# A change to a kernel

A Trainium2 kernel in raw Bass. Each change is traced through the code before it is run; then its result is given, and at the end why.

## The inputs

The reference program's inputs, by name, type and shape:

~~~text
r_dense_x: float32 [1024, 13]
r_discrete_x: int32 [1024, 26]
L0_rec_lin_emb: float32 [26, 100000, 1]
L0_rec_emb_W: float32 [26, 100000, 16]
L0_rec_dense_W: float32 [13, 1]
L0_rec_dense_b: float32 [1]
L0_rec_W1: float32 [429, 1024]
L0_rec_b1: float32 [1024]
L0_rec_bn1_g: float32 [1024]
L0_rec_bn1_b: float32 [1024]
L0_rec_W2: float32 [1024, 512]
L0_rec_b2: float32 [512]
L0_rec_bn2_g: float32 [512]
L0_rec_bn2_b: float32 [512]
L0_rec_W3: float32 [512, 256]
L0_rec_b3: float32 [256]
L0_rec_bn3_g: float32 [256]
L0_rec_bn3_b: float32 [256]
L0_rec_Wout: float32 [256, 1]
L0_rec_bout: float32 [1]
L0_rec_dense_proj: float32 [13, 16]
L0_rec_cin_W0: float32 [128, 39, 39]
L0_rec_cin_W1: float32 [128, 128, 39]
L0_rec_cin_W2: float32 [128, 128, 39]
L0_rec_cin_out_W: float32 [384, 1]
L0_rec_cin_out_b: float32 [1]
~~~

## The kernel

This version passes the check below. Parts that the changes do not touch are left out, as marked.

~~~python
import concourse.bass as bass
from concourse import mybir
from contextlib import ExitStack
import math
P = 128
B = 1024
NS = 26
ND = 13
N = NS + ND
D = 16
V = 100000
F = 128
NT = B // P
NPAIR = NT // 2
DG = 4
NG = D // DG
CW = DG * P
NCH = 2 * NG
ROT = 21
RPT = 3
KT = ROT // RPT
KR = RPT * N
KQ = 2 * N
SLOT = N + 1
XR = 2 * SLOT + 1
EW = SLOT * D
DIN = NS * D + ND
H1, H2, H3 = 1024, 512, 256
K0, K1, K2, K3 = 4, H1 // P, H2 // P, H3 // P
KLAST = DIN - (K0 - 1) * P
PW = 2 * P
ROWS = [K1, K1, K1, K2, K2, K2, K3, K3, K3, 3, K3]
AT = [sum(ROWS[:i]) for i in range(len(ROWS) + 1)]
NPRM = AT[-1]
# ... lines 35 to 41 stand in the diff
          W3, b3, g3, be3, Wout, bout, dense_proj, cin_W0, cin_W1, cin_W2, cin_out_W, cin_out_b,
          consts, out):
    fp32 = mybir.dt.float32
    fr = mybir.dt.float32r
    i32 = mybir.dt.int32
    ALU = mybir.AluOpType
    ACT = mybir.ActivationFunctionType
    AX = mybir.AxisListType
    emb_rows = emb_W.rearrange("f v d -> (f v) d")
    lin_rows = lin_emb.rearrange("f v d -> (f v) d")
    with ExitStack() as ctx:
        def sb(name, shape, dt=fp32):
            return ctx.enter_context(nc.sbuf_tensor(name, shape, dt))
        def pb(name, shape, dt=fp32):
            return ctx.enter_context(nc.psum_tensor(name, shape, dt))
# ... lines 57 to 62 stand in the diff
        scale = sb("scale", [P, K1 + K2 + K3])
        shift = sb("shift", [P, K1 + K2 + K3])
        scalars = sb("scalars", [P, 3])
# ... lines 66 to 82 stand in the diff
        dns = sb("dns", [P, NT, ND])
        L = sb("L", [P, 2, NS])
# ... lines 85 to 97 stand in the diff
        res = sb("res", [P, NT])
        with ExitStack() as early:
            def eb(name, shape, dt=fp32):
                return early.enter_context(nc.sbuf_tensor(name, shape, dt))
# ... lines 102 to 108 stand in the diff
        QL = [sb(f"QL{s}", [KR, CW], fr) for s in range(RING)]
        with ExitStack() as early:
            raw = eb("raw", [P, 2 * F * N])
        w2raw, w1raw = raw[:, 0:F * N], raw[:, F * N:2 * F * N]
        at1, at2 = K0 * H1, K0 * H1 + K2 * H3
        d1raw, d3raw, d2raw = raw[:, 0:at1], raw[:, at1:at2], raw[:, at2:at2 + K1 * H2]
        x1 = sb("x1", [P, CW])
        A1 = sb("A1", [P, K1, PW])
        A1H = sb("A1H", [P, K1, PW], fr)
        A1L = sb("A1L", [P, K1, PW], fr)
        A2, A2H, A2L = A1[:, 0:K2, :], A1H[:, 0:K2, :], A1L[:, 0:K2, :]
        A3 = sb("A3", [P, K3, NPAIR, PW])
        red = sb("red", [P, NT, P])
        redc = sb("redc", [P, P])
        psS = [pb(f"psS{s}", [P, 512]) for s in range(2)]
        psR = [pb(f"psR{s}", [P, 512]) for s in range(2)]
        psA = [pb(f"psA{s}", [P, 512]) for s in range(2)]
        psB = [pb(f"psB{s}", [P, 512]) for s in range(2)]
        idx_in = sem("idx_in")
        w2_in = sem("w2_in")
        w1_in = sem("w1_in")
        w0_in = sem("w0_in")
        prm_in = sem("prm_in")
        cst_in = sem("cst_in")
        small_in = sem("small_in")
        d1_in = sem("d1_in")
        d2_in = sem("d2_in")
        d3_in = sem("d3_in")
        emb_in = [sem(f"emb_in{p}") for p in range(2)]
        lin_in = sem("lin_in")
        out_st = sem("out_st")
        pool_step = sem("pool_step")
        pool_go = sem("pool_go")
        lin_done = sem("lin_done")
        ones_set = sem("ones_set")
        prm_ps = sem("prm_ps")
# ... lines 145 to 150 stand in the diff
        t_sb = sem("t_sb")
        sym_step = sem("sym_step")
        rotw_done = sem("rotw_done")
        rt_ps = sem("rt_ps")
        rt_hi = sem("rt_hi")
        rt_lo = sem("rt_lo")
        sel_done = sem("sel_done")
        wh_done = sem("wh_done")
        wl_done = sem("wl_done")
        prod_done = sem("prod_done")
        hi_done = sem("hi_done")
        lo_done = sem("lo_done")
        st_full = sem("st_full")
        st_free = sem("st_free")
        rot_full = sem("rot_full")
        mul_done = sem("mul_done")
        qh_done = sem("qh_done")
        ql_done = sem("ql_done")
        acc_done = sem("acc_done")
        x1_done = sem("x1_done")
# ... lines 171 to 176 stand in the diff
        fin_sb = sem("fin_sb")
# ... lines 178 to 205 stand in the diff
                         W3.rearrange("(k p) n -> p k n", p=P)).then_inc(d3_in, 16)
            sp.wait_ge(fin_sb, 1)
            sp.dma_start(out.rearrange("(p t) o -> p (t o)", t=NT), res[:, :]).then_inc(out_st, 16)
            sp.wait_ge(out_st, 16)
        @block.gpsimd
        def _(pool):
            def gather(dst, idx_col, rows, f, done):
                pool.indirect_dma_start(dst, None, rows, bass.IndirectOffsetOnAxis(ap=idx_col, axis=0),
                                        element_offset=f * V * rows.shape[1]).then_inc(done, 16)
            def gather_lin(dst):
                for p in range(2):
                    for f in range(NS):
                        gather(dst[:, p, f:f + 1], idx_lin[:, p, f:f + 1], lin_rows, f, lin_in)
            def gather_emb_next(i, copied):
                for p in range(2):
                    pool.wait_ge(emb_in[p], 16 * NS * i + 16 * NS)
                nc.gpsimd.tensor_copy(idx_emb[:, :, :], idx[:, bass.ds(2 * i + 2, 2), :]).then_inc(pool_step, 1)
                pool.wait_ge(pool_step, copied)
                for p in range(2):
                    pool.wait_ge(lo_done, 2 * i + p + 1)
                    pool.wait_ge(st_free, emptied(i, "dn", p))
# ... lines 227 to 238 left out
            with pool.Fori(1, NPAIR - 1) as i:
                gather_emb_next(i, 3 * i + 1)
                pool.wait_ge(lin_in, 2 * 16 * NS * i)
                nc.gpsimd.tensor_copy(lin[:, bass.ds(i - 1, 1), :, :].rearrange("p a t f -> p (a t) f"),
                                      L[:, :, :]).then_inc(pool_step, 1)
                nc.gpsimd.tensor_copy(idx_lin[:, :, :], idx[:, bass.ds(2 * i, 2), :]).then_inc(pool_step, 1)
                pool.wait_ge(pool_step, 3 * i + 3)
                pool.sem_inc(pool_go, 1)
                gather_lin(L)
            pool.wait_ge(lin_in, 2 * 16 * NS * (NPAIR - 1))
            nc.gpsimd.tensor_copy(lin[:, NPAIR - 2, :, :], L[:, :, :]).then_inc(lin_done, 1)
            nc.gpsimd.tensor_copy(idx_lin[:, :, :], idx[:, 2 * NPAIR - 2:2 * NPAIR, :]).then_inc(pool_step, 1)
            pool.wait_ge(pool_step, 3 * (NPAIR - 1) + 1)
            gather_lin(lin[:, NPAIR - 1, :, :])
# ... lines 253 to 288 stand in the diff
            def x_transpose(i, c):
                p, g = c // NG % 2, c % NG
                if g == 0:
# ... lines 292 to 298 stand in the diff
                for k in range(K0):
                    last = nc.tensor.transpose(ps[:, k * P:(k + 1) * P], E[t % 2][:, k * P:(k + 1) * P], ident[:, :])
                last.then_inc(st_full, 1)
            def x_copies(i, c):
                pe.wait_ge(st_free, emptied(i, "xt", c))
                ps = stage_bank(i, "x3", c)
                mm(ps[0:KR, :], sel[:, KT, :], XT[c % 2][:, :], start=True, stop=True).then_inc(st_full, 1)
            def rotate(i, c, k):
                r = KT * c + k
                if k == 0:
                    pe.wait_ge(st_free, emptied(i, "xt", c))
                if r >= 2:
                    pe.wait_ge(mul_done, KT * NCH * i + r - 1)
                mm(psR[r % 2][0:KR, :], sel[:, k, :], XT[c % 2][:, :], start=True, stop=True).then_inc(rot_full, 1)
            def products(i, c, k):
                pe.wait_ge(ql_done, KT * (NCH * i + c) + k + 1)
                ka = KQ if k == KT - 1 else KR
                q = (KT * c + k) % RING
                h, l = QH[q][:, :], QL[q][:, :]
                first, lastk = k == 0, k == KT - 1
                mm(psA[c % 2][:, :], AH[0:ka, k, :], h[0:ka, :], start=first, stop=False)
                mm(psA[c % 2][:, :], AH[0:ka, k, :], l[0:ka, :], start=False, stop=False)
                mm(psA[c % 2][:, :], AL[0:ka, k, :], h[0:ka, :], start=False, stop=lastk)
                mm(psB[c % 2][:, :], BH[:, k, :], h, start=first, stop=False)
                mm(psB[c % 2][:, :], BH[:, k, :], l, start=False, stop=False)
# ... lines 324 to 417 stand in the diff
                act.wait_ge(mul_done, KT * NCH * i + r + 1)
                copy(QH[r % RING][:, :], Q[r % 4][:, :]).then_inc(qh_done, 1)
            def empty_xt(i, c):
                copy(XT[c % 2][:, :], full(i, "xt", c)[0:XR, :]).then_inc(st_free, 1)
            def empty_x3(i, c):
                copy(X3[c % 2][:, :], full(i, "x3", c)[0:KR, :]).then_inc(st_free, 1)
# ... lines 424 to 457 stand in the diff
            act.wait_ge(d2_in, 16)
            copy(W2H[:, :, :].rearrange("p k n -> p (k n)"), d2raw).then_inc(wh_done, 1)
            act.wait_ge(d3_in, 16)
            copy(W3H[:, :, :].rearrange("p k n -> p (k n)"), d3raw).then_inc(wh_done, 1)
# ... lines 462 to 527 stand in the diff
                nc.vector.tensor_scalar(scale[:, o:o + m], prm[:, AT[3 * l + 1]:AT[3 * l + 2]], RSQ, None,
                                        ALU.mult).then_inc(aff, 1)
# ... lines 530 to 545 stand in the diff
                nc.vector.tensor_copy(E[p][:, NS * D:DIN], x)
                tt(E[p][:, (NS + 1) * D:].rearrange("b (j d) -> b j d", d=D),
                   dns[:, bass.ds(2 * i + t, 1), :].rearrange("b a j -> b j a").broadcast_to([P, ND, D]),
                   proj[:, :, :], ALU.mult).then_inc(prod_done, 1)
            def split_low(i, t):
# ... lines 551 to 557 stand in the diff
                    dve.wait_ge(st_free, emptied(i, "x3", c))
                if r >= 4:
                    dve.wait_ge(ql_done, KT * NCH * i + r - 3)
                dve.wait_ge(rot_full, KT * NCH * i + r + 1)
                tt(Q[r % 4][:, :], psR[r % 2][0:KR, :], X3[c % 2][:, :], ALU.mult).then_inc(mul_done, 1)
            def subtract(i, c, k):
                r = KT * c + k
                dve.wait_ge(qh_done, KT * NCH * i + r + 1)
                tt(QL[r % RING][:, :], Q[r % 4][:, :], QH[r % RING][:, :].bitcast(fp32),
                   ALU.subtract).then_inc(ql_done, 1)
            def chunk_products(i, c, between):
                for k in range(KT):
                    multiply(i, c, k)
                    if k:
                        subtract(i, c, k - 1)
                    between(k)
                subtract(i, c, KT - 1)
            def chunk_sum(i, c):
                dve.wait_ge(x1_done, NCH * i + c + 1)
                nc.vector.scalar_tensor_tensor(x1[:, :], psB[c % 2][:, :], prm[:, CW0:CW0 + 1], x1[:, :],
                                               ALU.add, ALU.mult).then_inc(xy_done, 1)
                dve.wait_ge(xy_done, NCH * i + c + 1)
                total = red[:, bass.ds(2 * i + c // NG, 1), :].rearrange("c a b -> c (a b)")
                part = total if c % NG == 0 else redc[:, :]
                nc.vector.tensor_reduce(part, x1[:, :].rearrange("c (d b) -> c b d", d=DG), AX.X,
                                        ALU.add).then_inc(red_done, 1)
                if c % NG:
# ... lines 585 to 602 stand in the diff
            tt(W1L[0:KLAST, K0 - 1, :], d1raw[0:KLAST, (K0 - 1) * H1:K0 * H1],
               W1H[0:KLAST, K0 - 1, :].bitcast(fp32), ALU.subtract).then_inc(wl_done, 1)
            dve.wait_ge(wh_done, 2)
            tt(W2L[:, :, :].rearrange("p k n -> p (k n)"), d2raw,
               W2H[:, :, :].rearrange("p k n -> p (k n)").bitcast(fp32), ALU.subtract).then_inc(wl_done, 1)
            dve.wait_ge(wh_done, 3)
            tt(W3L[:, :, :].rearrange("p k n -> p (k n)"), d3raw,
               W3H[:, :, :].rearrange("p k n -> p (k n)").bitcast(fp32), ALU.subtract).then_inc(wl_done, 1)
            def pair(i, final):
                for c in range(NCH):
                    t = (c + 3) // NG
# ... lines 614 to 624 stand in the diff
            pair(NPAIR - 1, True)
            dve.wait_ge(lin_done, 1)
            dve.wait_ge(lin_in, 2 * 16 * NS * NPAIR)
            nc.vector.tensor_reduce(lsum[:, :], lin[:, :, :, :].rearrange("b q t f -> b (q t) f"), AX.X,
                                    ALU.add).then_inc(aff, 1)
            tt(dlin[:, :, :], dns[:, :, :], dW[:, :].rearrange("b (a j) -> b a j", a=1).broadcast_to([P, NT, ND]),
               ALU.mult).then_inc(aff, 1)
            nc.vector.tensor_reduce(bias[:, :], scalars[:, :], AX.X, ALU.add).then_inc(aff, 1)
            dve.wait_ge(aff, steps + 3)
            nc.vector.tensor_reduce(dsum[:, :], dlin[:, :, :], AX.X, ALU.add).then_inc(aff, 1)
            dve.wait_ge(aff, steps + 4)
# ... lines 636 to 643 stand in the diff
    slot = [f if f < NS else f + 1 for f in range(N)]
    for k in range(KT + 1):
        for j in range(RPT):
            for i in range(N):
                col = k * KR + j * N + i
                rot = RPT * k + j
                if k < KT and rot == ROT - 1:
                    c[XR - 1, col] = 1.0
                    continue
                f = slot[(i + rot) % N] if k < KT else slot[i]
                c[f, col] = c[SLOT + f, col] = 1.0
    c[:, SELW:] = np.eye(P, dtype=np.float32)
# ... lines 656 to 675 left out
~~~

## The check

Each version is built for the chip and then run in the instruction-level simulator with its race detector on. The run must end, and the outputs must be finite and agree with the reference within bounds. A version can fail by a data race, a semaphore race, a deadlock, NaN or inf, wrong values, a read of memory that it has not written, or a refusal by the build. The simulator fills memory that was never written with NaN and refuses most reads of bytes that still belong to an earlier tile.

## Change 1, to the kernel above

~~~diff
--- before.py
+++ after.py
@@ -35,7 +35,15 @@
 CW0, CW1, CW2, WO = AT[9], AT[9] + 1, AT[9] + 2, AT[10]
 RSQ = 1.0 / math.sqrt(1.0 + 1e-5)
 RING = 8
-LAYER_AFTER = {3: 1, 4: 2, 5: 3}
+MP = N // 3
+PLAN = {(c, 2): ("xt", c + 2) for c in range(NCH)} | {(c, 5): ("x3", c + 2) for c in range(NCH)}
+PLAN |= {(c, 3): ("dn", (c + 2) // NG) for c in (NG - 2, 2 * NG - 2)}
+PLAN |= {(3, 0): ("out", 1, 0), (3, 3): ("out", 1, 1), (3, 4): ("out", 1, 2), (3, 6): ("out", 1, 3),
+         (4, 0): ("out", 1, 4), (4, 3): ("out", 1, 5), (4, 4): ("out", 1, 6), (4, 6): ("out", 1, 7),
+         (5, 6): ("out", 2, 0), (6, 0): ("out", 2, 1), (6, 4): ("out", 2, 2), (6, 6): ("out", 2, 3),
+         (7, 4): ("out", 3, 0), (7, 6): ("out", 3, 1)}
+SPLITS = {(4, 2): (1, 0, K1 // 2), (5, 1): (1, K1 // 2, K1 // 2), (7, 1): (2, 0, K2)}
+SW = N + ROT - 2
 TB = 12
 SELW = (KT + 1) * KR
 def build(nc, dense_x, discrete_x, lin_emb, emb_W, dense_W, dense_b, W1, b1, g1, be1, W2, b2, g2, be2,
@@ -57,6 +65,7 @@
         def sem(name):
             return ctx.enter_context(nc.semaphore(name))
         ident = sb("ident", [P, P])
+        identr = sb("identr", [P, P], fr)
         sel = sb("sel", [XR, KT + 1, KR], fr)
         ones = sb("ones", [P, 1])
         prm = sb("prm", [P, NPRM])
@@ -66,17 +75,26 @@
         bias = sb("bias", [P, 1])
         proj = sb("proj", [P, ND, D])
         dW = sb("dW", [P, ND])
+        cwH = sb("cwH", [P, 2], fr)
+        cwL = sb("cwL", [P, 2], fr)
         Vx = sb("Vx", [P, SLOT])
+        VxH = sb("VxH", [P, SLOT], fr)
+        VxL = sb("VxL", [P, SLOT], fr)
         AH = sb("AH", [KR, KT, P], fr)
         AL = sb("AL", [KR, KT, P], fr)
         BH = sb("BH", [KR, KT, P], fr)
         BL = sb("BL", [KR, KT, P], fr)
+        with ExitStack() as early:
+            C2H, C2L, C1H, C1L = [early.enter_context(nc.sbuf_tensor(name, [P, F * N], fr))
+                                  for name in ("C2H", "C2L", "C1H", "C1L")]
         W1H = sb("W1H", [P, K0, H1], fr)
         W1L = sb("W1L", [P, K0, H1], fr)
         W2H = sb("W2H", [P, K1, H2], fr)
         W2L = sb("W2L", [P, K1, H2], fr)
         W3H = sb("W3H", [P, K2, H3], fr)
         W3L = sb("W3L", [P, K2, H3], fr)
+        A0H = sb("A0H", [P, K0, PW], fr)
+        A0L = sb("A0L", [P, K0, PW], fr)
         idx = sb("idx", [P, NT, NS], i32)
         idx_emb = sb("idx_emb", [P, 2, NS], i32)
         idx_lin = sb("idx_lin", [P, 2, NS], i32)
@@ -85,13 +103,11 @@
         lin = sb("lin", [P, NPAIR, 2, NS])
         dlin = sb("dlin", [P, NT, ND])
         E = [sb(f"E{p}", [P, EW]) for p in range(2)]
-        EE = [sb(f"EE{p}", [P, D, XR]) for p in range(2)]
+        EE = [sb(f"EE{p}", [P, D, XR], fr) for p in range(2)]
         XT = [sb(f"XT{p}", [XR, CW], fr) for p in range(2)]
         X3 = [sb(f"X3{p}", [KR, CW]) for p in range(2)]
         Q = [sb(f"Q{s}", [KR, CW]) for s in range(4)]
         A0 = sb("A0", [P, K0, P])
-        A0H = sb("A0H", [P, K0, PW], fr)
-        A0L = sb("A0L", [P, K0, PW], fr)
         lsum = sb("lsum", [P, NT])
         dsum = sb("dsum", [P, NT])
         base = sb("base", [P, NT])
@@ -102,7 +118,7 @@
             cst = eb("cst", [XR, SELW])
             prm_rows = eb("prm_rows", [NPRM, P])
             T = eb("T", [P, N, SLOT])
-            sym = eb("sym", [P, N, 2 * N])
+            sym = eb("sym", [P, N * (SW + 1)])
             rotw = eb("rotw", [P, ROT, N])
             w0raw = eb("w0raw", [P, N * N])
         QH = [sb(f"QH{s}", [KR, CW], fr) for s in range(RING)]
@@ -145,6 +161,12 @@
         prm_sb = sem("prm_sb")
         aff = sem("aff")
         aff_done = sem("aff_done")
+        c2h_done = sem("c2h_done")
+        c2l_done = sem("c2l_done")
+        c1h_done = sem("c1h_done")
+        c1l_done = sem("c1l_done")
+        vh_done = sem("vh_done")
+        vl_done = sem("vl_done")
         v_ps = sem("v_ps")
         v_sb = sem("v_sb")
         t_ps = sem("t_ps")
@@ -171,6 +193,8 @@
         xy_done = sem("xy_done")
         red_done = sem("red_done")
         tot_done = sem("tot_done")
+        in_h = sem("in_h")
+        in_l = sem("in_l")
         act_h = sem("act_h")
         act_l = sem("act_l")
         fin_ps = sem("fin_ps")
@@ -178,28 +202,35 @@
         block = ctx.enter_context(nc.Block())
         jobs = [("xt", 0), ("dn", 0), ("x3", 0), ("xt", 1), ("x3", 1)]
         before = len(jobs)
-        for c in range(NCH):
-            jobs += [("xt", c + 2)] + [("dn", (c + 2) // NG)] * (c + 2 in (NG, 2 * NG)) + [("x3", c + 2)]
-            if c in LAYER_AFTER:
-                jobs += [("out", LAYER_AFTER[c], m) for m in range((K1, K2, K3)[LAYER_AFTER[c] - 1])]
+        jobs += [PLAN[c, k] for c in range(NCH) for k in range(KT) if (c, k) in PLAN]
         job = {name: n for n, name in enumerate(jobs)}
         STP = len(jobs) - before
-        assert STP % 2 == 0 and all(job[kind, n + m] == job[kind, n] + STP
-                                    for kind, n, m in (("xt", 0, NCH), ("xt", 1, NCH), ("x3", 0, NCH), ("dn", 0, 2)))
+        last_jobs = [x for x in jobs if x[0] == "out" or x[1] < (NCH if x[0] != "dn" else 2)]
+        last_job = {name: n for n, name in enumerate(last_jobs)}
+        assert STP % 2 == 0
+        assert all(job[kind, n + m] - STP <= job[kind, n]
+                   for kind, n, m in (("xt", 0, NCH), ("xt", 1, NCH), ("x3", 0, NCH), ("x3", 1, NCH), ("dn", 0, 2)))
+        def number(i, name):
+            return (last_job if isinstance(i, int) and i == NPAIR - 1 else job)[name]
         def emptied(i, *name):
-            return STP * i + job[name] + 1
+            return STP * i + number(i, name) + 1
         @block.sync
         def _(sp):
             sp.dma_start(idx[:, :, :], discrete_x.rearrange("(p t) f -> p t f", t=NT)).then_inc(idx_in, 16)
-            sp.dma_start(cst[:, :], consts[0:XR, 0:SELW]).then_inc(cst_in, 16)
-            sp.dma_start(ident[:, :], consts[:, SELW:SELW + P]).then_inc(cst_in, 16)
+            sp.dma_start(w0raw[:, :], cin_W0.rearrange("f m n -> f (m n)")).then_inc(w0_in, 16)
             sp.dma_start(w2raw, cin_W2.rearrange("g f m -> g (f m)")).then_inc(w2_in, 16)
             sp.dma_start(w1raw, cin_W1.rearrange("f c n -> f (c n)")).then_inc(w1_in, 16)
-            sp.wait_ge(v_ps, 1)
+            sp.dma_start(dns[:, :, :], dense_x.rearrange("(p t) f -> p t f", t=NT)).then_inc(small_in, 16)
+            sp.dma_start(proj[:, :, :].rearrange("p j d -> p (j d)"),
+                         dense_proj.rearrange("j d -> (j d)").partition_broadcast(P)).then_inc(small_in, 16)
+            sp.dma_start(dW[:, :], dense_W.rearrange("j o -> (j o)").partition_broadcast(P)).then_inc(small_in, 16)
+            for j, src in enumerate((dense_b, bout, cin_out_b)):
+                sp.dma_start(scalars[:, j:j + 1], src.partition_broadcast(P)).then_inc(small_in, 16)
+            sp.wait_ge(c2l_done, 4)
             sp.dma_start(d1raw[:, 0:(K0 - 1) * H1].rearrange("p (k n) -> p k n", n=H1),
                          W1[0:(K0 - 1) * P, :].rearrange("(k p) n -> p k n", p=P)).then_inc(d1_in, 16)
             sp.dma_start(d1raw[0:KLAST, (K0 - 1) * H1:K0 * H1], W1[(K0 - 1) * P:DIN, :]).then_inc(d1_in, 16)
-            sp.wait_ge(t_ps, 1)
+            sp.wait_ge(c1l_done, 3)
             sp.dma_start(d2raw.rearrange("p (k n) -> p k n", n=H2),
                          W2.rearrange("(k p) n -> p k n", p=P)).then_inc(d2_in, 16)
             sp.dma_start(d3raw.rearrange("p (k n) -> p k n", n=H3),
@@ -253,36 +284,39 @@
         @block.tensor
         def _(pe):
             mm = nc.tensor.matmul
-            pe.wait_ge(cst_in, 32)
-            pe.wait_ge(prm_in, 16 * len(ROWS))
-            nc.tensor.transpose(psS[0][:, 0:NPRM], prm_rows[:, :], ident[0:NPRM, 0:NPRM]).then_inc(prm_ps, 1)
-            pe.wait_ge(prm_sb, 1)
-            pe.wait_ge(w2_in, 16)
-            w2v = w2raw.rearrange("g (f m) -> g m f", m=N)
-            for m in range(N):
-                last = mm(psS[1][:, m:m + 1], w2v[:, m, :], prm[:, CW2:CW2 + 1], start=True, stop=True)
-            last.then_inc(v_ps, 1)
-            pe.wait_ge(v_sb, 1)
-            pe.wait_ge(w1_in, 16)
-            w1v = w1raw.rearrange("f (c n) -> f n c", n=N)
-            tb = [psA[0], psB[0], psA[1], psB[1]]
-            for n in range(N):
-                j = n % TB * SLOT
-                last = mm(tb[n // TB][:, j:j + SLOT], w1v[:, n, :], Vx[:, :], start=True, stop=True)
-            last.then_inc(t_ps, 1)
+            rt_banks = [psR[0], psR[1], psA[1], psB[1]]
             def rotations(which):
                 pe.wait_ge(rotw_done, which + 1)
                 for k in range(KT):
                     r = which * KT + k
-                    if r >= 2:
-                        pe.wait_ge(rt_lo, r - 1)
-                    nc.tensor.transpose(psR[r % 2][0:KR, 0:P],
+                    if r >= 4:
+                        pe.wait_ge(rt_lo, r - 3)
+                    nc.tensor.transpose(rt_banks[r % 4][0:KR, 0:P],
                                         rotw[:, RPT * k:RPT * k + RPT, :].rearrange("c r i -> c (r i)"),
                                         ident[:, :]).then_inc(rt_ps, 1)
+            pe.wait_ge(cst_in, 32)
+            pe.wait_ge(prm_in, 16 * len(ROWS))
+            nc.tensor.transpose(psS[0][:, 0:NPRM], prm_rows[:, :], ident[0:NPRM, 0:NPRM]).then_inc(prm_ps, 1)
             rotations(0)
-            rotations(1)
+            c2h, c2l, c1h, c1l = [x[:, :].rearrange("g (f m) -> g m f", m=N) for x in (C2H, C2L, C1H, C1L)]
+            for m in range(N):
+                if m % MP == 0:
+                    pe.wait_ge(c2l_done, m // MP + 2)
+                for w, v, first, last in ((c2h, cwH, True, False), (c2l, cwH, False, False), (c2h, cwL, False, True)):
+                    done = mm(psS[1][:, 2 * m:2 * m + 2], w[:, m, :], v[:, :], start=first, stop=last)
+            done.then_inc(v_ps, 1)
+            pe.wait_ge(vl_done, 1)
+            pe.wait_ge(rt_lo, KT)
+            tb = [psA[0], psB[0], psA[1], psB[1]]
+            for n in range(N):
+                if n % MP == 0:
+                    pe.wait_ge(c1l_done, n // MP + 1)
+                j = n % TB * SLOT
+                for w, v, first, last in ((c1h, VxH, True, False), (c1l, VxH, False, False), (c1h, VxL, False, True)):
+                    done = mm(tb[n // TB][:, j:j + SLOT], w[:, n, :], v[:, :], start=first, stop=last)
+            done.then_inc(t_ps, 1)
             def stage_bank(i, *name):
-                n = job[name]
+                n = number(i, name)
                 if n >= 2:
                     pe.wait_ge(st_free, STP * i + n - 1)
                 return psS[n % 2]
@@ -292,7 +326,8 @@
                     pe.wait_ge(lo_done, 2 * i + c // NG + 1)
                 ps = stage_bank(i, "xt", c)
                 for d in range(DG):
-                    last = nc.tensor.transpose(ps[0:XR, d * P:(d + 1) * P], EE[p][:, g * DG + d, :], ident[:, :])
+                    last = mm(ps[0:XR, d * P:(d + 1) * P], EE[p][:, g * DG + d, :], identr[:, :],
+                              start=True, stop=True)
                 last.then_inc(st_full, 1)
             def dnn_transpose(i, t):
                 ps = stage_bank(i, "dn", t)
@@ -324,94 +359,111 @@
                 last = mm(psB[c % 2][:, :], BL[:, k, :], h, start=False, stop=lastk)
                 if lastk:
                     last.then_inc(acc_done, 1)
-            def layer(i, n):
-                kk, mt = {1: (K0, K1), 2: (K1, K2), 3: (K2, K3)}[n]
+            def outputs(i, n, m):
+                kk = (K0, K1, K2)[n - 1]
                 wh, wl, xh, xl = {1: (W1H, W1L, A0H, A0L), 2: (W2H, W2L, A1H, A1L), 3: (W3H, W3L, A2H, A2L)}[n]
-                pe.wait_ge(wl_done, n)
-                pe.wait_ge(act_l, 4 * i + n + 1)
-                for m in range(mt):
-                    ps = stage_bank(i, "out", n, m)
-                    for k in range(kk):
-                        rows = KLAST if n == 1 and k == K0 - 1 else P
-                        w, v = wh[0:rows, k, m * P:(m + 1) * P], wl[0:rows, k, m * P:(m + 1) * P]
-                        mm(ps[:, 0:PW], w, xh[0:rows, k, :], start=k == 0, stop=False)
-                        mm(ps[:, 0:PW], w, xl[0:rows, k, :], start=False, stop=False)
-                        last = mm(ps[:, 0:PW], v, xh[0:rows, k, :], start=False, stop=k == kk - 1)
-                    last.then_inc(st_full, 1)
-            pe.wait_ge(sel_done, 1)
-            pe.wait_ge(rt_lo, 2 * KT)
+                if m == 0:
+                    pe.wait_ge(wl_done, n)
+                    if n == 1:
+                        pe.wait_ge(in_l, 2 * i + 2)
+                    else:
+                        pe.wait_ge(act_l, 3 * i + n)
+                ps = stage_bank(i, "out", n, m)
+                for k in range(kk):
+                    rows = KLAST if n == 1 and k == K0 - 1 else P
+                    w, v = wh[0:rows, k, m * P:(m + 1) * P], wl[0:rows, k, m * P:(m + 1) * P]
+                    mm(ps[:, 0:PW], w, xh[0:rows, k, :], start=k == 0, stop=False)
+                    mm(ps[:, 0:PW], w, xl[0:rows, k, :], start=False, stop=False)
+                    last = mm(ps[:, 0:PW], v, xh[0:rows, k, :], start=False, stop=k == kk - 1)
+                last.then_inc(st_full, 1)
+            pe.wait_ge(sel_done, 2)
             x_transpose(0, 0)
             dnn_transpose(0, 0)
             x_copies(0, 0)
             x_transpose(0, 1)
             x_copies(0, 1)
+            rotations(1)
+            pe.wait_ge(rt_lo, 2 * KT)
             for k in range(KT):
                 rotate(0, 0, k)
+            run = {"xt": x_transpose, "dn": dnn_transpose, "x3": x_copies, "out": outputs}
             def pair(i, final):
                 for c in range(NCH):
                     for k in range(KT):
                         if not (final and c + 1 == NCH):
                             rotate(i, c + 1, k)
                         products(i, c, k)
-                        if k == 2 and not (final and c + 2 >= NCH):
-                            x_transpose(i, c + 2)
-                            if c + 2 == NG or c + 2 == 2 * NG:
-                                dnn_transpose(i, (c + 2) // NG)
-                        if k == 5 and not (final and c + 2 >= NCH):
-                            x_copies(i, c + 2)
-                    if c in LAYER_AFTER:
-                        layer(i, LAYER_AFTER[c])
+                        what, *which = PLAN.get((c, k), (None,))
+                        if what == "out" or what and not (final and c + 2 >= NCH):
+                            run[what](i, *which)
+                        if final and c + 1 == NCH and k < NT - 2:
+                            if k == 0:
+                                pe.wait_ge(mul_done, KT * NT * NG)
+                            logits(psR[0], k).then_inc(fin_ps, 1)
+            def logits(bank, t):
+                for k in range(K3):
+                    mm(bank[:, t:t + 1], A3[:, k, t // 2, t % 2 * P:(t % 2 + 1) * P],
+                       prm[:, WO + k:WO + k + 1], start=k == 0, stop=False)
+                pe.wait_ge(tot_done, (t + 1) * (NG - 1))
+                return mm(bank[:, t:t + 1], red[:, t, :], ones[:, :], start=False, stop=True)
             with pe.Fori(0, NPAIR - 1) as i:
                 pair(i, False)
             pair(NPAIR - 1, True)
-            pe.wait_ge(tot_done, NT * (NG - 1))
             pe.wait_ge(st_free, emptied(NPAIR - 1, "out", 3, K3 - 1))
-            ps = psR[0]
-            for t in range(NT):
-                mm(ps[:, t:t + 1], red[:, t, :], ones[:, :], start=True, stop=False)
-                for k in range(K3):
-                    last = mm(ps[:, t:t + 1], A3[:, k, t // 2, t % 2 * P:(t % 2 + 1) * P],
-                              prm[:, WO + k:WO + k + 1], start=False, stop=k == K3 - 1)
-            last.then_inc(fin_ps, 1)
+            for t in (NT - 2, NT - 1):
+                logits(psR[1], t).then_inc(fin_ps, 1)
         @block.scalar
         def _(act):
+            act.dma_start(prm_rows[CW0:CW0 + 3, :], cin_out_W.rearrange("(m p) o -> m (p o)", p=P)).then_inc(prm_in, 16)
             rows = [b1, g1, be1, b2, g2, be2, b3, g3, be3]
             for j, src in enumerate(rows):
                 act.dma_start(prm_rows[AT[j]:AT[j + 1], :], src.rearrange("(m p) -> m p", p=P)).then_inc(prm_in, 16)
-            act.dma_start(prm_rows[CW0:CW0 + 3, :], cin_out_W.rearrange("(m p) o -> m (p o)", p=P)).then_inc(prm_in, 16)
             act.dma_start(prm_rows[WO:WO + K3, :], Wout.rearrange("(m p) o -> m (p o)", p=P)).then_inc(prm_in, 16)
-            act.dma_start(w0raw[:, :], cin_W0.rearrange("f m n -> f (m n)")).then_inc(w0_in, 16)
-            act.dma_start(dns[:, :, :], dense_x.rearrange("(p t) f -> p t f", t=NT)).then_inc(small_in, 16)
-            act.dma_start(proj[:, :, :].rearrange("p j d -> p (j d)"),
-                          dense_proj.rearrange("j d -> (j d)").partition_broadcast(P)).then_inc(small_in, 16)
-            act.dma_start(dW[:, :], dense_W.rearrange("j o -> (j o)").partition_broadcast(P)).then_inc(small_in, 16)
-            for j, src in enumerate((dense_b, bout, cin_out_b)):
-                act.dma_start(scalars[:, j:j + 1], src.partition_broadcast(P)).then_inc(small_in, 16)
+            act.dma_start(ident[:, :], consts[:, SELW:SELW + P]).then_inc(cst_in, 16)
+            act.dma_start(cst[:, :], consts[0:XR, 0:SELW]).then_inc(cst_in, 16)
             copy = nc.scalar.copy
             act.wait_ge(cst_in, 32)
+            copy(identr[:, :], ident[:, :]).then_inc(sel_done, 1)
             copy(sel[:, :, :].rearrange("r k m -> r (k m)"), cst[:, :]).then_inc(sel_done, 1)
             act.wait_ge(prm_ps, 1)
             copy(prm[:, :], psS[0][:, 0:NPRM]).then_inc(prm_sb, 1)
+            rt_banks = [psR[0], psR[1], psA[1], psB[1]]
+            def high_rotations(which):
+                for r in range(which * KT, (which + 1) * KT):
+                    act.wait_ge(rt_ps, r + 1)
+                    copy((AH, BH)[which][:, r % KT, :], rt_banks[r % 4][0:KR, 0:P]).then_inc(rt_hi, 1)
+            def high_piece(dst, src, j, done):
+                view = [x.rearrange("g (f m) -> g f m", m=N)[:, :, j * MP:(j + 1) * MP] for x in (dst, src)]
+                copy(*view).then_inc(done, 1)
+            high_rotations(0)
+            act.wait_ge(prm_sb, 1)
+            copy(cwH[:, :], prm[:, CW2:CW2 + 2]).then_inc(c2h_done, 1)
+            act.wait_ge(w2_in, 16)
+            for j in range(3):
+                high_piece(C2H[:, :], w2raw, j, c2h_done)
+            act.wait_ge(w1_in, 16)
+            high_piece(C1H[:, :], w1raw, 0, c1h_done)
             act.wait_ge(v_ps, 1)
-            act.wait_ge(prm_sb, 1)
             copy(Vx[:, N:SLOT], prm[:, CW1:CW1 + 1])
-            copy(Vx[:, 0:N], psS[1][:, 0:N]).then_inc(v_sb, 1)
+            copy(Vx[:, 0:N], psS[1][:, 0:2 * N:2]).then_inc(v_sb, 1)
+            act.wait_ge(v_sb, 1)
+            copy(VxH[:, :], Vx[:, :]).then_inc(vh_done, 1)
+            for j in (1, 2):
+                high_piece(C1H[:, :], w1raw, j, c1h_done)
             act.wait_ge(t_ps, 1)
             for j, ps in enumerate([psA[0], psB[0], psA[1], psB[1]]):
                 n = min(TB, N - j * TB)
                 last = copy(T[:, j * TB:j * TB + n, :].rearrange("c n m -> c (n m)"), ps[:, 0:n * SLOT])
             last.then_inc(t_sb, 1)
-            for r in range(2 * KT):
-                act.wait_ge(rt_ps, r + 1)
-                copy((AH, BH)[r // KT][:, r % KT, :], psR[r % 2][0:KR, 0:P]).then_inc(rt_hi, 1)
             def full(i, *name):
-                act.wait_ge(st_full, STP * i + job[name] + 1)
-                return psS[job[name] % 2]
+                n = number(i, name)
+                act.wait_ge(st_full, STP * i + n + 1)
+                return psS[n % 2]
             def split_high(i, t):
                 p = t % 2
                 act.wait_ge(emb_in[p], 16 * NS * (i + t // 2 + 1))
                 act.wait_ge(prod_done, 2 * i + t + 1)
-                nc.scalar.copy(EE[p][:, :, 0:SLOT].bitcast(fr),
+                nc.scalar.copy(EE[p][:, :, 0:SLOT],
                                E[p][:, :].rearrange("b (n d) -> b d n", d=D)).then_inc(hi_done, 1)
             def round_high(i, c, k):
                 r = KT * c + k
@@ -424,34 +476,37 @@
             def empty_dnn(i, t):
                 ps = full(i, "dn", t)
                 if t:
-                    act.wait_ge(act_l, 4 * i + t)
+                    act.wait_ge(in_l, 2 * i + t)
                 copy(A0[:, :, :].rearrange("a k b -> a (k b)"), ps[:, :]).then_inc(st_free, 1)
             def high_dnn_input(i, t):
                 p = t % 2
                 act.wait_ge(st_free, emptied(i, "dn", t))
-                copy(A0H[:, :, p * P:(p + 1) * P], A0[:, :, :]).then_inc(act_h, 1)
-            def relu(i, n):
-                mt, off = {1: (K1, 0), 2: (K2, K1), 3: (K3, K1 + K2)}[n]
-                for m in range(mt):
-                    ps = full(i, "out", n, m)
-                    dst = {1: lambda: A1[:, m, :], 2: lambda: A2[:, m, :],
-                           3: lambda: A3[:, m, bass.ds(i, 1), :].rearrange("c a b -> c (a b)")}[n]()
-                    nc.scalar.activation(dst, ps[:, 0:PW], ACT.Relu, bias=shift[:, off + m:off + m + 1],
-                                                scale=scale[:, off + m:off + m + 1]).then_inc(st_free, 1)
-                if n < 3:
-                    act.wait_ge(st_free, emptied(i, "out", n, mt - 1))
-                    src, dst = {1: (A1[:, :, :], A1H[:, :, :]), 2: (A2, A2H)}[n]
-                    copy(dst, src).then_inc(act_h, 1)
-            act.wait_ge(ones_set, 1)
+                copy(A0H[:, :, p * P:(p + 1) * P], A0[:, :, :]).then_inc(in_h, 1)
+            def relu(i, n, m):
+                o = (0, K1, K1 + K2)[n - 1] + m
+                if n == 3:
+                    dst = A3[:, m, bass.ds(i, 1), :].rearrange("c a b -> c (a b)")
+                else:
+                    dst = (A1, A2)[n - 1][:, m, :]
+                nc.scalar.activation(dst, full(i, "out", n, m)[:, 0:PW], ACT.Relu, bias=shift[:, o:o + 1],
+                                     scale=scale[:, o:o + 1]).then_inc(st_free, 1)
+            def high_activations(i, n, m0, mt):
+                act.wait_ge(st_free, emptied(i, "out", n, m0 + mt - 1))
+                src, dst = ((A1, A1H), (A2, A2H))[n - 1]
+                copy(dst[:, m0:m0 + mt, :], src[:, m0:m0 + mt, :]).then_inc(act_h, 1)
+            run = {"xt": empty_xt, "dn": empty_dnn, "x3": empty_x3, "out": relu}
+            act.wait_ge(ones_set, 2)
             split_high(0, 0)
             empty_xt(0, 0)
             empty_dnn(0, 0)
             empty_x3(0, 0)
             empty_xt(0, 1)
             empty_x3(0, 1)
-            high_dnn_input(0, 0)
+            high_rotations(1)
             for k in range(KT):
                 round_high(0, 0, k)
+                if k == 2:
+                    high_dnn_input(0, 0)
             act.wait_ge(d1_in, 32)
             copy(W1H[:, 0:K0 - 1, :].rearrange("p k n -> p (k n)"), d1raw[:, 0:(K0 - 1) * H1])
             copy(W1H[0:KLAST, K0 - 1, :], d1raw[0:KLAST, (K0 - 1) * H1:K0 * H1]).then_inc(wh_done, 1)
@@ -462,66 +517,82 @@
             act.wait_ge(aff_done, 1)
             act.wait_ge(wl_done, 3)
             def pair(i, final):
+                def empty(c, k):
+                    what, *which = PLAN.get((c, k), (None,))
+                    if what == "out" or what and not (final and c + 2 >= NCH):
+                        run[what](i, *which)
                 for c in range(NCH):
                     if c + 3 in (NG, 2 * NG) and not (final and c + 3 == 2 * NG):
                         split_high(i, (c + 3) // NG)
                     for k in range(KT):
                         if not (final and c + 1 == NCH):
                             round_high(i, c + 1, k)
-                        if k == 3 and not (final and c + 2 >= NCH):
-                            empty_xt(i, c + 2)
-                            if c + 2 in (NG, 2 * NG):
-                                empty_dnn(i, (c + 2) // NG)
-                        if k == 6 and not (final and c + 2 >= NCH):
-                            empty_x3(i, c + 2)
-                            if c + 2 in (NG, 2 * NG):
-                                high_dnn_input(i, (c + 2) // NG)
+                        if k:
+                            empty(c, k - 1)
+                        if (c, k) in SPLITS:
+                            high_activations(i, *SPLITS[c, k])
+                        if k == 5 and PLAN.get((c, 3), ("",))[0] == "dn" and not (final and c + 2 >= NCH):
+                            high_dnn_input(i, (c + 2) // NG)
                     act.wait_ge(acc_done, NCH * i + c + 1)
                     if final and c + 1 == NCH:
                         act.wait_ge(red_done, NCH * i + c)
                     copy(x1[:, :], psA[c % 2][:, :]).then_inc(x1_done, 1)
-                    if c in LAYER_AFTER:
-                        relu(i, LAYER_AFTER[c])
+                    empty(c, KT - 1)
             with act.Fori(0, NPAIR - 1) as i:
                 pair(i, False)
             pair(NPAIR - 1, True)
         @block.vector
         def _(dve):
             tt = nc.vector.tensor_tensor
-            nc.vector.memset(ones[:, :], 1.0)
+            nc.vector.memset(ones[:, :], 1.0).then_inc(ones_set, 1)
+            dve.wait_ge(ones_set, 1)
             for p in range(2):
                 nc.vector.memset(E[p][:, DIN:SLOT * D - ND * D], 0.0)
-                last = nc.vector.memset(EE[p][:, :, XR - 1:XR], 1.0)
+                last = nc.vector.tensor_copy(EE[p][:, :, XR - 1:XR], ones[:, :].rearrange("p (a b) -> p a b", a=1).broadcast_to([P, D, 1]))
             last.then_inc(ones_set, 1)
             def rotations(which, src):
-                n = 4 * which
-                for h in range(2):
-                    last = tt(sym[:, :, h * N:(h + 1) * N], src, src.rearrange("c m n -> c n m"), ALU.add)
-                last.then_inc(sym_step, 1)
-                dve.wait_ge(sym_step, n + 1)
+                n = 3 * which
                 if which:
                     dve.wait_ge(rt_ps, KT)
-                flat = sym[:, :, :].rearrange("c m n -> c (m n)")
-                for k in range(ROT - 1):
-                    last = nc.vector.tensor_copy(rotw[:, k, :], flat[:, k:k + (2 * N + 1) * (N - 1) + 1:2 * N + 1])
+                view = sym[:, 0:N * SW].rearrange("c (m n) -> c m n", n=SW)
+                turned = src.rearrange("c m n -> c n m")
+                tt(view[:, :, 0:N], src, turned, ALU.add)
+                tt(view[:, :, N:SW], src[:, :, 0:SW - N], turned[:, :, 0:SW - N], ALU.add).then_inc(sym_step, 1)
+                dve.wait_ge(sym_step, n + 1)
+                nc.vector.tensor_copy(rotw[:, 0:ROT - 1, :],
+                                      sym[:, :].rearrange("c (i j) -> c j i", j=SW + 1)[:, 0:ROT - 1, :])
+                if which:
+                    last = nc.vector.tensor_copy(rotw[:, ROT - 1, :], T[:, :, N])
+                else:
+                    last = nc.vector.memset(rotw[:, ROT - 1, :], 0.0)
                 last.then_inc(sym_step, 1)
-                if which:
-                    nc.vector.tensor_copy(rotw[:, ROT - 1, :], T[:, :, N]).then_inc(sym_step, 1)
-                else:
-                    nc.vector.memset(rotw[:, ROT - 1, :], 0.0).then_inc(sym_step, 1)
-                dve.wait_ge(sym_step, n + 3)
-                nc.vector.tensor_scalar(rotw[:, 0, :], rotw[:, 0, :], 0.5, None, ALU.mult).then_inc(sym_step, 1)
-                dve.wait_ge(sym_step, n + 4)
-                nc.vector.tensor_copy(dlin[:, 0, 0:1], ones[:, :]).then_inc(rotw_done, 1)
-            def low_weights(r0, r1):
-                for r in range(r0, r1):
+                dve.wait_ge(sym_step, n + 2)
+                nc.vector.tensor_scalar(rotw[:, 0, :], rotw[:, 0, :], 0.5, None, ALU.mult).then_inc(rotw_done, 1)
+            rt_banks = [psR[0], psR[1], psA[1], psB[1]]
+            def low_rotations(which):
+                lo, hi = ((AL, AH), (BL, BH))[which]
+                for r in range(which * KT, (which + 1) * KT):
                     dve.wait_ge(rt_hi, r + 1)
-                    lo, hi = ((AL, AH), (BL, BH))[r // KT]
-                    tt(lo[:, r % KT, :], psR[r % 2][0:KR, 0:P], hi[:, r % KT, :].bitcast(fp32),
+                    tt(lo[:, r % KT, :], rt_banks[r % 4][0:KR, 0:P], hi[:, r % KT, :].bitcast(fp32),
                        ALU.subtract).then_inc(rt_lo, 1)
+            def low_piece(lo, src, hi, j, done):
+                view = [x.rearrange("g (f m) -> g f m", m=N)[:, :, j * MP:(j + 1) * MP] for x in (lo, src, hi)]
+                tt(view[0], view[1], view[2].bitcast(fp32), ALU.subtract).then_inc(done, 1)
             dve.wait_ge(w0_in, 16)
             rotations(0, w0raw[:, :].rearrange("c (m n) -> c m n", n=N))
-            dve.wait_ge(prm_sb, 1)
+            low_rotations(0)
+            dve.wait_ge(c2h_done, 1)
+            tt(cwL[:, :], prm[:, CW2:CW2 + 2], cwH[:, :].bitcast(fp32), ALU.subtract).then_inc(c2l_done, 1)
+            for j in range(3):
+                dve.wait_ge(c2h_done, j + 2)
+                low_piece(C2L[:, :], w2raw, C2H[:, :], j, c2l_done)
+            dve.wait_ge(c1h_done, 1)
+            low_piece(C1L[:, :], w1raw, C1H[:, :], 0, c1l_done)
+            dve.wait_ge(vh_done, 1)
+            tt(VxL[:, :], Vx[:, :], VxH[:, :].bitcast(fp32), ALU.subtract).then_inc(vl_done, 1)
+            for j in (1, 2):
+                dve.wait_ge(c1h_done, j + 1)
+                low_piece(C1L[:, :], w1raw, C1H[:, :], j, c1l_done)
             o = 0
             steps = 0
             for l, m in enumerate((K1, K2, K3)):
@@ -530,16 +601,10 @@
                 dve.wait_ge(aff, steps + 1)
                 tt(shift[:, o:o + m], prm[:, AT[3 * l]:AT[3 * l + 1]], scale[:, o:o + m], ALU.mult).then_inc(aff, 1)
                 dve.wait_ge(aff, steps + 2)
-                tt(shift[:, o:o + m], shift[:, o:o + m], prm[:, AT[3 * l + 2]:AT[3 * l + 3]],
-                   ALU.add).then_inc(aff, 1)
-                steps += 3
+                last = tt(shift[:, o:o + m], shift[:, o:o + m], prm[:, AT[3 * l + 2]:AT[3 * l + 3]], ALU.add)
+                last.then_inc(aff_done if l == 2 else aff, 1)
+                steps += 3 if l < 2 else 2
                 o += m
-            dve.wait_ge(aff, steps)
-            nc.vector.tensor_copy(dlin[:, 1, 0:1], ones[:, :]).then_inc(aff_done, 1)
-            low_weights(0, KT)
-            dve.wait_ge(t_sb, 1)
-            rotations(1, T[:, :, 0:N])
-            low_weights(KT, 2 * KT)
             def dense_parts(i, t):
                 p = t % 2
                 x = dns[:, bass.ds(2 * i + t, 1), :].rearrange("b a j -> b (a j)")
@@ -551,7 +616,7 @@
                 p = t % 2
                 dve.wait_ge(hi_done, 2 * i + t + 1)
                 tt(EE[p][:, :, SLOT:2 * SLOT], E[p][:, :].rearrange("b (n d) -> b d n", d=D),
-                   EE[p][:, :, 0:SLOT], ALU.subtract).then_inc(lo_done, 1)
+                   EE[p][:, :, 0:SLOT].bitcast(fp32), ALU.subtract).then_inc(lo_done, 1)
             def multiply(i, c, k):
                 r = KT * c + k
                 if k == 0:
@@ -585,18 +650,21 @@
                     dve.wait_ge(red_done, NCH * i + c + 1)
                     tt(total, total, redc[:, :], ALU.add).then_inc(tot_done, 1)
             def low_dnn_input(i, t):
-                p = t % 2
-                dve.wait_ge(act_h, 4 * i + t + 1 + (2 if t == 2 else 0))
-                s = slice(p * P, (p + 1) * P)
-                tt(A0L[:, :, s], A0[:, :, :], A0H[:, :, s].bitcast(fp32), ALU.subtract).then_inc(act_l, 1)
-            def low_layer(i, n):
-                dve.wait_ge(act_h, 4 * i + 2 + n)
-                x, h, l = {1: (A1[:, :, :], A1H[:, :, :], A1L[:, :, :]), 2: (A2, A2H, A2L)}[n]
-                tt(l, x, h.bitcast(fp32), ALU.subtract).then_inc(act_l, 1)
+                dve.wait_ge(in_h, 2 * i + t + 1)
+                s = slice(t % 2 * P, (t % 2 + 1) * P)
+                tt(A0L[:, :, s], A0[:, :, :], A0H[:, :, s].bitcast(fp32), ALU.subtract).then_inc(in_l, 1)
+            def low_activations(i, piece, n, m0, mt):
+                dve.wait_ge(act_h, 3 * i + piece + 1)
+                x, h, l = ((A1, A1H, A1L), (A2, A2H, A2L))[n - 1]
+                tt(l[:, m0:m0 + mt, :], x[:, m0:m0 + mt, :], h[:, m0:m0 + mt, :].bitcast(fp32),
+                   ALU.subtract).then_inc(act_l, 1)
             dve.wait_ge(small_in, 6 * 16)
             dense_parts(0, 0)
             split_low(0, 0)
-            chunk_products(0, 0, lambda k: low_dnn_input(0, 0) if k == 2 else None)
+            dve.wait_ge(t_sb, 1)
+            rotations(1, T[:, :, 0:N])
+            low_rotations(1)
+            chunk_products(0, 0, lambda k: low_dnn_input(0, 0) if k == 3 else None)
             dve.wait_ge(wh_done, 1)
             tt(W1L[:, 0:K0 - 1, :].rearrange("p k n -> p (k n)"), d1raw[:, 0:(K0 - 1) * H1],
                W1H[:, 0:K0 - 1, :].rearrange("p k n -> p (k n)").bitcast(fp32), ALU.subtract)
@@ -614,11 +682,16 @@
                     if c + 3 in (NG, 2 * NG) and not (final and t == 2):
                         dense_parts(i, t)
                         split_low(i, t)
-                    if not (final and c + 1 == NCH):
-                        l = LAYER_AFTER.get(c - 1, 3)
-                        chunk_products(i, c + 1, lambda k: low_layer(i, l) if k == 2 and l < 3 else None)
-                    if c + 2 in (NG, 2 * NG) and not (final and c + 2 >= NCH):
-                        low_dnn_input(i, (c + 2) // NG)
+                    def between(k):
+                        if (c, k) in SPLITS:
+                            low_activations(i, list(SPLITS).index((c, k)), *SPLITS[c, k])
+                        if k == 6 and PLAN.get((c, 3), ("",))[0] == "dn" and not (final and c + 2 >= NCH):
+                            low_dnn_input(i, (c + 2) // NG)
+                    if final and c + 1 == NCH:
+                        for k in range(KT):
+                            between(k)
+                    else:
+                        chunk_products(i, c + 1, between)
                     chunk_sum(i, c)
             with dve.Fori(0, NPAIR - 1) as i:
                 pair(i, False)
@@ -636,8 +709,10 @@
             nc.vector.scalar_tensor_tensor(base[:, :], lsum[:, :], bias[:, 0:1], dsum[:, :], ALU.add,
                                            ALU.add).then_inc(aff, 1)
             dve.wait_ge(aff, steps + 5)
-            dve.wait_ge(fin_ps, 1)
-            tt(res[:, :], psR[0][:, 0:NT], base[:, :], ALU.add).then_inc(fin_sb, 1)
+            dve.wait_ge(fin_ps, NT - 2)
+            tt(res[:, 0:NT - 2], psR[0][:, 0:NT - 2], base[:, 0:NT - 2], ALU.add)
+            dve.wait_ge(fin_ps, NT)
+            tt(res[:, NT - 2:NT], psR[1][:, NT - 2:NT], base[:, NT - 2:NT], ALU.add).then_inc(fin_sb, 1)
 def _consts():
     import numpy as np
     c = np.zeros((P, SELW + P), np.float32)
~~~

### Trace

1. Hunks in order.
- `LAYER_AFTER` becomes `PLAN`, `SPLITS`, `MP`, `SW`.
- New SBUF tensors: `identr`, `cwH/cwL`, `VxH/VxL`, and `C2H..C1L` in a closed `early` scope. `A0H/A0L` move after `W3L`.
- `EE` becomes float32r. `sym` becomes `[P, N*(SW+1)]`.
- New semaphores: `c2h/c2l/c1h/c1l_done`, `vh/vl_done`, `in_h`, `in_l`.
- Job table: `jobs` from `PLAN`, plus `last_jobs` and `number`.
- Sync and ACT queues: loads moved, with new waits on `c2l_done` and `c1l_done`.
- PE: v and T products in split form, `rt_banks` of four, transposes as matmuls, `outputs` and `logits`.
- ACT: high pieces, `high_rotations`, `relu`, `high_activations`.
- DVE: `rotations` rewritten, low pieces, `aff_done`, `between`, and two final adds.

2. Space. The C tensors take 4 * 128*39*4 = 79872 bytes. The tensors placed after them, `W1H..A0L`, take 32768 + 32768 + 8192 + 8192 = 81920, so the overlay adds nothing. `identr`, `cw*` and `Vx*` add 512 + 16 + 320 = 848 bytes. `cst..w0raw` sum to 29060, below the 32768 of `QH/QL` that reuse them. The summed total is about 220276 of 229376 bytes, roughly 9 KB from the physical limit. The earlier version, 848 bytes smaller, already exceeded 212992 and was built, so that lower figure does not bind here.

3. Does an overlay write land on live C data? ACT writes `W1H` and `A0H` only after `act.wait_ge(t_ps, 1)`, and PE raises `t_ps` after its last C matmul. DVE writes `A0L` after `in_h` and `W1L` after `wh_done`, both raised by ACT after that wait. Ordered.

4. `raw`: `d1raw` is words 0..4095, inside `w2raw` (0..4991). Its load waits `c2l_done` 4, which is one for `cwL` and three pieces, each after ACT's matching `c2h_done`. `d3raw` reaches 5119 and `d2raw` 9215, both into `w1raw`; they wait `c1l_done` 3. Ordered.

5. v and T counts. `c2h_done` is 1 for `cwH`, then 2, 3, 4. PE at m = 0, 13, 26 waits `c2l_done` 2, 3, 4. DVE waits `c1h_done` 1, then `vh_done`, then 2 and 3; ACT issues them in that order around `v_ps`. No circular wait appears. Each three-matmul group finishes before the next `start=True` in that bank. The Trainium skill's PSUM page says such a start clears bits and not data, so finished columns survive.

6. `prm[:, CW2:CW2 + 2]` reads columns CW2 and WO, both inside the 47 copied ones. `psS[1][:, 0:2 * N:2]` takes 39 of the 78 written columns. Both are written before they are read.

7. `EE` as stationary operand: 128 x 81, with `identr` moving 128 columns, giving 81 x 128 in PSUM. The last column is written by the `tensor_copy` from `ones` after `ones_set` 1. ACT waits `ones_set` 2 before `split_high`. The bytes have a writer.

8. Does `sym` expose unwritten words? SW = 39 + 21 - 2 = 58. The writes cover words 0..2261. The diagonal read is i*59 + j with i up to 38 and j up to 19, at most 2242 + 19 = 2261. Everything read is written, and word i*58 + (i + j) is the intended diagonal.

9. `rotations` semaphores, first call: `n = 3 * which` is 0. The first `tt` has no increment; the second has `.then_inc(sym_step, 1)`, making 1. `dve.wait_ge(sym_step, n + 1)` needs 1 and passes. The large `tensor_copy` has no increment. The `memset`, as `last`, raises `sym_step` to 2. `dve.wait_ge(sym_step, n + 2)` needs 2 and passes. The `tensor_scalar` now increments `rotw_done` instead of `sym_step`. The call therefore adds two.

10. Second call, `rotations(1, T[:, :, 0:N])`: n = 3 and `sym_step` stands at 2. `dve.wait_ge(rt_ps, KT)` passes after PE's first seven transposes. The second `tt` raises `sym_step` to 3. `dve.wait_ge(sym_step, n + 1)` needs 4.
Does anything else add to it? The old body added four per call and used `n = 4 * which`, which matched. In the printed code `sym_step` is incremented only inside `rotations`: the second `tt` and `last`. The next increment, `last`, stands behind the blocked wait on the same queue. The unprinted lines lie at the start of the gpsimd program and from the end of the constants on, and the printed lines give them no part in this step semaphore.

11. Spread of the stall. DVE never issues the `tensor_scalar` that makes `rotw_done` 2. PE reaches `rotations(1)` after `x_copies(0, 1)` and blocks at `pe.wait_ge(rotw_done, which + 1)`. ACT blocks in `high_rotations(1)` at `rt_ps` 8. Sync blocks at `fin_sb`. No engine can release DVE.

12. Is the second call reached? `t_sb` follows `t_ps`, which closes by step 5. `split_low(0, 0)` needs `hi_done` 1, which ACT gives after `ones_set` 2, the first embeddings and `prod_done` 1; DVE raises the last in `dense_parts`. The call is reached on every schedule.

13. Faults before that point: `rotations(0)` on PE uses banks `psR[0]`, `psR[1]`, `psA[1]`, `psB[1]`, and from r = 4 waits `rt_lo` r - 3. T's writes into `psA[1]` and `psB[1]` wait `rt_lo` 7. DVE reads each bank after `rt_hi`, so it does not collide with ACT's read. `psS[1]` is rewritten for `dn` 0 after `vl_done`, which follows ACT's read of it. No race is seen.

14. Affine tail: `last.then_inc(aff_done if l == 2 else aff, 1)` with `steps` 3 + 3 + 2 = 8 equals the real `aff` count. The final waits `steps + 3` to `steps + 5` fit.

15. Job table, briefly: 32 jobs per pair, numbers 5 to 36, STP = 32. `xt` 8 gives 28 - 32 = -4 against 0, `xt` 9 gives 1 against 3, `x3` 8 gives -1 against 2, `x3` 9 gives 3 against 4, and `dn` 2 gives -3 against 1. The assertions hold. The early waits ask for slightly later jobs, for example `x3` 1 of the next pair asks for `out` 3,1; ACT empties that after its `x1` copy, with no need of that DVE step. `in_h` reaches 2i + 2 for t = 1 and 2i + 3 for t = 2, as DVE waits.

16. Weighing. The one certain fault is the base `3 * which` against two increments per call: the second call asks for 4 when only 3 can arrive. It depends on no timing, and nothing earlier in the printed code fails. The forecast is a hang in setup, with DVE, PE and ACT waiting for ever.

Verdict before the run: it deadlocks (chance of passing: 3 in 100).

### Result

The version deadlocked.

~~~text
DeadlockException: Deadlock detected!
simulate(): machine quiescent with 27 timeline(s) still parked — deadlock:
  core 0 I-1373: parked on SemWait { wait: SyncWait { sync_type: semaphore, id: 133, ant_name: Some("rotw_done"), wait_mode: sem_ge_imm, wait_value: Some(2), wait_reg: None }, receive_overhead_ns: 12 }
  core 0 I-320: parked on SemWait { wait: SyncWait { sync_type: semaphore, id: 142, ant_name: Some("lo_done"), wait_mode: sem_ge_imm, wait_value: Some(2), wait_reg: None }, receive_overhead_ns: 8 }
  core 0 I-3458: parked on SemWait { wait: SyncWait { sync_type: semaphore, id: 134, ant_name: Some("rt_ps"), wait_mode: sem_ge_imm, wait_value: Some(8), wait_reg: None }, receive_overhead_ns: 8 }
[cut]
~~~

## Trying a fix

Step 10 found this fault. The message's `rotw_done` 2 is PE's wait and `rt_ps` 8 is ACT's, both from step 11; `lo_done` 2 is Pool's wait for the DVE's second `split_low`. The base must match two increments per call.

~~~diff
--- before.py
+++ after.py
@@ -552,5 +552,5 @@
             last.then_inc(ones_set, 1)
             def rotations(which, src):
-                n = 3 * which
+                n = 2 * which
                 if which:
                     dve.wait_ge(rt_ps, KT)
~~~

The second call starts at `sym_step` 2 and now waits for 3 and 4, which its own two increments supply, so DVE reaches `rotw_done` 2. Both waits still cover their producers. No space or other count changes. The risk is a fault the stall hid: the `PLAN` order, the reuse of `A1`, or the split `logits`. Their printed counts, `act_l` 3 and `in_l` 2 per pair and `mul_done` 224, agree. Chance of passing: 87 in 100.

The patched version passed the check.

The run confirms that the base of two per call ends the deadlock, and that no second fault lay behind it in the simulator; the patched version was not run on a chip. The patch cures the fault: each wait in the second call still covers the increment it needs. It gives up no overlap and no part of the change. `sym_step` is used in no other printed helper, so no other place needs mending.

## Why change 1 failed

The rule comes from the code: a wait for a count above the total that the increments can still reach never ends. Before the change, `rotations` made four increments per call, which matched `n = 4 * which`; the new body and the new multiplier disagree. A chip would hang likewise, though that was not run.

The trace in hindsight. Steps 9 and 10 decided it, with the right cause.

Step 11's "Sync blocks at `fin_sb`" holds: sync must first pass `sp.wait_ge(c2l_done, 4)` and `sp.wait_ge(c1l_done, 3)`, and both are met before the second call. Step 11 leaves out Pool's wait on `lo_done`; this is an omission, not an error.

Step 2 is false in its total. With each overlay counted once at its larger size, the printed shapes sum to 212596 bytes before any padding, not about 220276, and to 211748 for the earlier version. Both lie below the limit of about 208 KiB, so the earlier build does not show that this limit fails to bind. The tensors do fit, and the verdict does not rest on that total.

Step 10 relied on left-out lines for no further `sym_step` increment; the deadlock, and the pass of the patched version, bear that out.

To carry over. When a helper called more than once on a running semaphore gains, loses or moves an increment, or its multiplier changes, recount the increments per call and compare them with the multiplier in its wait base, then run the second call by hand.
